# Rework of the GpSimd gather and scatter schedule in the expert phase: static unrolling, direct index reads and a new output-buffer semaphore

A Trainium2 kernel in raw Bass, reviewed for correctness before it was run.

## The reference

~~~python
import numpy as np
import jax
import jax.numpy as jnp
def _softmax(x, axis=-1):
    return jax.nn.softmax(x, axis=axis)
def _gelu(x):
    return jax.nn.gelu(x, approximate=True)
def _silu(x):
    return jax.nn.silu(x)
def _sigmoid(x):
    return jax.nn.sigmoid(x)
def _layernorm(x, axis=-1, eps=1e-05):
    m = jnp.mean(x, axis=axis, keepdims=True)
    v = jnp.var(x, axis=axis, keepdims=True)
    return (x - m) / jnp.sqrt(v + eps)
def _scatter_add(tgt, idx, src, axis=0):
    return tgt.at[idx].add(src)
def _segment_sum(src, seg, n):
    return jax.ops.segment_sum(src, seg, n)
kernel_name = 'mk_adaln_d1_jaxref_r4_f4c4b8'
def setup_inputs(seed: int=0):
    np.random.seed(seed)
    _w = jnp.asarray
    def _L0_attn_setup():
        import jax, jax.numpy as jnp
        import numpy as np
        B, N, D_IN, D_OUT, H = (2, 512, 256, 256, 16)
        HEAD_DIM = D_OUT // H
        key = jax.random.key(seed)
        ks = jax.random.split(key, 8)
        s = 0.02
        return {'x': jax.random.normal(ks[0], (B, N, D_IN), dtype=jnp.float32), 'Wq': jax.random.normal(ks[1], (D_IN, D_OUT), dtype=jnp.float32) * s, 'Wk': jax.random.normal(ks[2], (D_IN, D_OUT), dtype=jnp.float32) * s, 'Wv': jax.random.normal(ks[3], (D_IN, D_OUT), dtype=jnp.float32) * s, 'Wo': jax.random.normal(ks[4], (D_OUT, D_OUT), dtype=jnp.float32) * s, 'bo': jnp.zeros((D_OUT,), dtype=jnp.float32), 'w': jax.random.uniform(ks[5], (H,), dtype=jnp.float32), 'v': jax.random.uniform(ks[6], (H,), dtype=jnp.float32)}
    _L0_attn_in = _L0_attn_setup()
    def _L0_ffn_setup():
        import jax, jax.numpy as jnp
        import numpy as np
        B, S, D = (4, 1024, 256)
        DD = 4 * D
        N_EXPERTS = 8
        CAPACITY = 1.0
        LN_EPS = 1e-05
        key = jax.random.key(seed)
        ks = jax.random.split(key, 8)
        s1 = 1.0 / np.sqrt(D)
        s2 = 1.0 / np.sqrt(DD)
        return {'x': jax.random.normal(ks[0], (B, S, D), jnp.float32), 'gate_w': jax.random.normal(ks[1], (N_EXPERTS, D), jnp.float32) * 0.02, 'ln_w': jnp.ones((D,), jnp.float32), 'ln_b': jnp.zeros((D,), jnp.float32), 'fc1s': jax.random.normal(ks[2], (N_EXPERTS, DD, D), jnp.float32) * s1, 'b1s': jax.random.normal(ks[3], (N_EXPERTS, DD), jnp.float32) * s1, 'fc2s': jax.random.normal(ks[4], (N_EXPERTS, D, DD), jnp.float32) * s2, 'b2s': jax.random.normal(ks[5], (N_EXPERTS, D), jnp.float32) * s2}
    _L0_ffn_in = _L0_ffn_setup()
    _L0_c = _w((lambda *s: np.random.randn(*s).astype(np.float32) * 0.05)(2, 256))
    _L0_wmod = _w((lambda *s: np.random.randn(*s).astype(np.float32) * 0.05)(256, 6 * 256) * 256 ** (-0.5))
    _d = {'L0_attn_x': _L0_attn_in['x'], 'L0_attn_Wq': _L0_attn_in['Wq'], 'L0_attn_Wk': _L0_attn_in['Wk'], 'L0_attn_Wv': _L0_attn_in['Wv'], 'L0_attn_Wo': _L0_attn_in['Wo'], 'L0_attn_bo': _L0_attn_in['bo'], 'L0_attn_w': _L0_attn_in['w'], 'L0_attn_v': _L0_attn_in['v'], 'L0_ffn_gate_w': _L0_ffn_in['gate_w'], 'L0_ffn_ln_w': _L0_ffn_in['ln_w'], 'L0_ffn_ln_b': _L0_ffn_in['ln_b'], 'L0_ffn_fc1s': _L0_ffn_in['fc1s'], 'L0_ffn_b1s': _L0_ffn_in['b1s'], 'L0_ffn_fc2s': _L0_ffn_in['fc2s'], 'L0_ffn_b2s': _L0_ffn_in['b2s'], 'L0_c': _L0_c, 'L0_wmod': _L0_wmod}
    _x0 = _d['L0_attn_x']
    _d['L0_attn_x'] = jax.random.normal(jax.random.fold_in(jax.random.key(seed), 1), (2, 2048, 256), dtype=_x0.dtype)
    del _x0
    return _d
def reference(L0_attn_x, L0_attn_Wq, L0_attn_Wk, L0_attn_Wv, L0_attn_Wo, L0_attn_bo, L0_attn_w, L0_attn_v, L0_ffn_gate_w, L0_ffn_ln_w, L0_ffn_ln_b, L0_ffn_fc1s, L0_ffn_b1s, L0_ffn_fc2s, L0_ffn_b2s, L0_c, L0_wmod):
    def _L0_attn_ref(x, Wq, Wk, Wv, Wo, bo, w, v):
        import jax, jax.numpy as jnp
        import numpy as np
        B, N, D_IN, D_OUT, H = (2, 512, 256, 256, 16)
        HEAD_DIM = D_OUT // H
        b, n, _ = x.shape
        h = w.shape[0]
        hd = Wq.shape[1] // h
        def proj(W):
            return (x @ W).reshape(b, n, h, hd).transpose(0, 2, 1, 3)
        q, k, val = (proj(Wq), proj(Wk), proj(Wv))
        pos = jnp.arange(n)
        R = jnp.abs(pos[:, None] - pos[None, :]).astype(x.dtype)
        wv = w[:, None, None]
        vv = v[:, None, None]
        R_hat = (1.0 + jnp.exp(vv)) / (1.0 + jnp.exp(vv - wv * R))
        scores = jax.nn.relu(jnp.einsum('bhqd,bhkd->bhqk', q, k)) * R_hat[None]
        causal = jnp.triu(jnp.ones((n, n), dtype=bool), k=1)
        scores = jnp.where(causal[None, None], -jnp.inf, scores)
        attn = jax.nn.softmax(scores / np.sqrt(hd).astype(x.dtype), axis=-1)
        ctx = jnp.einsum('bhqk,bhkd->bhqd', attn, val)
        ctx = ctx.transpose(0, 2, 1, 3).reshape(b, n, h * hd)
        return ctx @ Wo + bo
    def _L0_ffn_ref(x, gate_w, ln_w, ln_b, fc1s, b1s, fc2s, b2s):
        import jax, jax.numpy as jnp
        import numpy as np
        B, S, D = (4, 1024, 256)
        DD = 4 * D
        N_EXPERTS = 8
        CAPACITY = 1.0
        LN_EPS = 1e-05
        og_shape = x.shape
        d = og_shape[-1]
        xf = x.reshape(-1, d)
        bs = xf.shape[0]
        n = gate_w.shape[0]
        k = int(bs * CAPACITY) // n
        scores = jax.nn.softmax(xf @ gate_w.T, axis=-1)
        vals, idx = jax.lax.top_k(scores.T, k)
        kept_w = vals.T
        kept_idx = idx.T
        flat_idx = kept_idx.reshape(-1)
        y = xf[flat_idx].reshape(k, n, d)
        mu = y.mean(-1, keepdims=True)
        var = ((y - mu) ** 2).mean(-1, keepdims=True)
        y = (y - mu) * jax.lax.rsqrt(var + LN_EPS) * ln_w + ln_b
        h = jnp.einsum('knd,nfd->knf', y, fc1s) + b1s
        h = jax.nn.gelu(h, approximate=True)
        out = jnp.einsum('knf,ndf->knd', h, fc2s) + b2s
        out = out * kept_w[..., None]
        xf = xf.at[flat_idx].add(out.reshape(k * n, d))
        return xf.reshape(og_shape)
    x = L0_attn_x
    mod = (_silu(L0_c) @ L0_wmod).reshape(L0_c.shape[0], 6, 1, -1)
    sa, ca, ga, sb, cb, gb = (mod[:, 0], mod[:, 1], mod[:, 2], mod[:, 3], mod[:, 4], mod[:, 5])
    ga = (2 * (ga >= 0) - 1) * jnp.maximum(jnp.abs(ga), 0.25)
    gb = (2 * (gb >= 0) - 1) * jnp.maximum(jnp.abs(gb), 0.25)
    h = _layernorm(x, axis=-1) * (1 + ca) + sa
    x = x + ga * _L0_attn_ref(h, L0_attn_Wq, L0_attn_Wk, L0_attn_Wv, L0_attn_Wo, L0_attn_bo, L0_attn_w, L0_attn_v)
    h = _layernorm(x, axis=-1) * (1 + cb) + sb
    x = x + gb * _L0_ffn_ref(h, L0_ffn_gate_w, L0_ffn_ln_w, L0_ffn_ln_b, L0_ffn_fc1s, L0_ffn_b1s, L0_ffn_fc2s, L0_ffn_b2s)
    return x
_drawn_inputs = setup_inputs
def setup_inputs(seed=0):
    import zlib
    import numpy as np
    out = dict(_drawn_inputs(seed))
    spreads = {'L0_attn_bo': (0.0, 0.322), 'L0_ffn_ln_w': (1.0, 0.6), 'L0_ffn_ln_b': (0.0, 2.0)}
    factors = {'L0_attn_Wq': 8.0,
     'L0_attn_Wk': 8.0,
     'L0_attn_Wv': 8.0,
     'L0_attn_Wo': 8.0,
     'L0_attn_w': 8.0,
     'L0_attn_v': 8.0,
     'L0_ffn_b1s': 49.429,
     'L0_ffn_b2s': 64.0}
    for name, (base, spread) in spreads.items():
        noise = np.random.default_rng([zlib.crc32(name.encode()), seed]).standard_normal(out[name].shape)
        drawn = base * np.exp(spread * noise) if base else spread * noise
        out[name] = jnp.asarray(drawn.astype(out[name].dtype))
    for name, factor in factors.items():
        out[name] = (out[name] * factor).astype(out[name].dtype)
    return out
~~~

## The kernel before

This version passed the check below.

Parts that the change does not touch are left out, as marked.

~~~python
from contextlib import ExitStack
import concourse.bass as bass
from concourse import mybir
F32 = mybir.dt.float32
BF16 = mybir.dt.bfloat16
I32 = mybir.dt.int32
U32 = mybir.dt.uint32
ALU = mybir.AluOpType
ACT = mybir.ActivationFunctionType
AX = mybir.AxisListType
P = 128
B, N, D = 2, 2048, 256
H = 16
HD = D // H
TOK = B * N
NT = TOK // P
BT = N // P
KC = D // P
E = 8
F = 4 * D
FC = F // P
CAP = TOK // E
EC = CAP // P
EPS = 1e-5
NW = D + E
LN_GROUP = 4
NG = NT // LN_GROUP
GW = LN_GROUP * P
RW = N + P
MASKED = -1e30
LARGEST = 3.4028234663852886e38
VW = 32
C_ID, C_FULL, C_SAME, C_BELOW, C_TILE = (P * i for i in range(5))
C_ROW = C_TILE + NT * E
C_W = C_ROW + 1
def adaln_block(nc, x, c_t, wmod, wq, wk, wv, wo, bo, dist_w, dist_v, gate_t, ln_w, ln_b,
                fc1_t, b1, fc2_t, b2, consts, out):
    ctx = ExitStack()
    with ctx:
        def sb(name, shape, dt=F32):
            return ctx.enter_context(nc.sbuf_tensor(name, shape, dt))
        def ps(name, shape, dt=F32):
            return ctx.enter_context(nc.psum_tensor(name, shape, dt))
        def dram(name, shape, dt):
            return nc.dram_tensor(name, shape, dt, kind="Internal").ap()
# ... lines 46 to 84 left out
        loaded = [ctx.enter_context(nc.semaphore("loaded0")), ctx.enter_context(nc.semaphore("loaded1"))]
        compacted = [ctx.enter_context(nc.semaphore("compacted0")), ctx.enter_context(nc.semaphore("compacted1"))]
        inverted = ctx.enter_context(nc.semaphore("inverted"))
        compact = sb("compact", [P, B, BT])
        spread = [ctx.enter_context(nc.semaphore("spread0")), ctx.enter_context(nc.semaphore("spread1"))]
        dumped = [ctx.enter_context(nc.semaphore("dumped0")), ctx.enter_context(nc.semaphore("dumped1"))]
        ld_heads = [ctx.enter_context(nc.semaphore(f"ld_heads{g}")) for g in range(NG)]
        ctx_normed = ctx.enter_context(nc.semaphore("ctx_normed"))
        biased = ctx.enter_context(nc.semaphore("biased"))
        ld_x2 = [ctx.enter_context(nc.semaphore(f"ld_x2_{i}")) for i in range(4)]
# ... lines 95 to 116 left out
        HEADS_LOADS, DUMPED = 16 * 2 * KC, 16 * 4
# ... lines 118 to 121 left out
        def add_bias(nc, pool, g):
# ... lines 123 to 125 left out
            nc.gpsimd.tensor_tensor(part, part, bo_gated[:, g // (NG // B), :].unsqueeze(1).to_broadcast([P, LN_GROUP, D]),
                                    ALU.add).then_inc(biased, 1)
        def dump(eng, pv_saved_sem, need, sums, h, j, quads, order):
            eng.wait_ge(pv_saved_sem, need)
# ... lines 130 to 134 left out
        def load_head(sp, h, b):
# ... lines 136 to 143 left out
            src = factor_rows[bass.ds(h, 1), 0:N]
            sp.dma_start(factors[:, b, :], bass.AP(tensor=src.tensor, offset=src.offset, ap=[[1, P], [1, N]])).then_inc(loaded[b], 16)
        with ExitStack() as st, nc.Block() as block:
            sem = lambda name: st.enter_context(nc.semaphore(name))
# ... lines 148 to 159 left out
            PB, SPLITS = 3, 4
            psum_xt = st.enter_context(nc.psum_tensor("psum_xt", [P, KC, GW], F32))
            psum_proj = st.enter_context(nc.psum_tensor("psum_proj", [P, PB, GW], F32))
            psum_rows = st.enter_context(nc.psum_tensor("psum_rows", [P, 2, D], F32))
            psum_val = st.enter_context(nc.psum_tensor("psum_val", [P, 2, 2, D], F32))
# ... lines 165 to 169 left out
            PW = 3 * GW // 2
# ... lines 171 to 173 left out
            DQ = RW // 4
# ... lines 175 to 178 left out
            cs = st.enter_context(nc.sbuf_tensor("cs", [P, 4, KC, B], F32))
            dw_sb = st.enter_context(nc.sbuf_tensor("dw_sb", [P, 4], F32))
            bo_sb = st.enter_context(nc.sbuf_tensor("bo_sb", [P, D], F32))
            stats = st.enter_context(nc.sbuf_tensor("stats", [P, NT, 6], F32))
            gtmp = region_p[:, 1536:2048].rearrange("p (i d) -> p i d", i=2)
            XQ = NT // 4
            N_REST = 6
# ... lines 186 to 213 left out
            def _(pool):
# ... lines 215 to 227 left out
                pool.wait_ge(dist_iota, 4)
                nc.gpsimd.tensor_copy(bconst[:, :], const_f).then_inc(consts_done, 1)
                nc.gpsimd.memset(vblock[:, :, :, :], 0.0).then_inc(vblock_set, 1)
                pool.wait_ge(vblock_set, 1)
                nc.gpsimd.memset(vblock[:, :, :, HD:HD + 1], 1.0)
# ... lines 233 to 249 left out
            def _(act):
# ... lines 251 to 253 left out
                for i, v in enumerate((dist_w, dist_v)):
                    act.dma_start(dw_sb[:, i:i + 1], bass.AP(tensor=v.tensor, offset=v.offset, ap=[[0, P // H], *v.ap])).then_inc(ld_dist, 16)
                act.dma_start(wmod_sb[:, :, 2 * D:], wmod_v[:, :, 2 * D:]).then_inc(ld_rows, 16)
                act.dma_start(bo_sb[:, :], bass.AP(tensor=bo.tensor, offset=bo.offset, ap=[[0, P], [1, D]])).then_inc(ld_bo, 16)
                act.wait_ge(ld_c, 16)
                nc.scalar.activation(cs[:, 1, :, :], cs[:, 0, :, :], ACT.Exp, scale=-1.0).then_inc(silu_exp, 1)
# ... lines 260 to 298 left out
            def _(dve):
# ... lines 300 to 311 left out
                def distances():
                    dve.wait_ge(ld_dist, 32)
                    step(nc.vector.tensor_scalar(dw_sb[:, 3:4], dw_sb[:, 0:1], -1.0, None, ALU.mult))
                    dve.wait_ge(dist_iota, 4)
                    nc.vector.tensor_scalar(dist, dist, 0.0, None, ALU.max).then_inc(dist_iota, 1)
                def norm_group(i):
                    dve.wait_ge(ld_x[i], 16)
# ... lines 319 to 337 left out
                def transposed(g):
# ... lines 339 to 341 left out
                    nc.vector.tensor_scalar(ht[:, 1, g * GW:(g + 1) * GW], psum_xt[:, 1, :],
                                            modt[:, 3, g // (NG // B):g // (NG // B) + 1],
                                            modt[:, 1, g // (NG // B):g // (NG // B) + 1], ALU.mult, ALU.add).then_inc(ht1_done, 1)
                def remainder(u):
                    dve.wait_ge(part1, u + 1)
# ... lines 347 to 463 left out
def attention(nc, o):
# ... lines 465 to 470 left out
    SB, SW = 4, 512
    STREAMS = 4
    ROUNDS = 17
    GROUPS = 2 * B
    NR = ROUNDS * GROUPS
    BATCHES = (4, 4, 4, 5)
    NBT = GROUPS * len(BATCHES)
    TB = 3
    LEAD = 20
    PV_LAG = 3.2
    LOADS = 7 * 16
# ... lines 482 to 492 left out
    NTL = len(tiles)
    number = {tile: n for n, tile in enumerate(tiles)}
    ON_DVE = (14, 10, 6, 4, 2)
    RELU_ON_ACT = (15, 13, 12, 11, 9, 8)
    SHIFT_BLOCKS, RELU_BLOCKS, RELU_GAP = 7, 5, 1.2
# ... lines 498 to 506 left out
    NS = len(slots)
# ... lines 508 to 561 left out
    FREE_SCALED, FREE_TURNED, FREE_EXP, FREE_PV, FREE_SAVED = SB, NR // 2, TB, NBT, 1
# ... lines 563 to 605 left out
    with ExitStack() as st, nc.Block() as block:
        sem = lambda name: st.enter_context(nc.semaphore(name))
# ... lines 608 to 612 left out
        score_ps = st.enter_context(nc.psum_tensor("score_ps", [P, SB, SW], F32))
        turn_ps = st.enter_context(nc.psum_tensor("turn_ps", [P, TB, SW], F32))
        pv_ps = st.enter_context(nc.psum_tensor("pv_ps", [P, 4, P], F32))
        maxima = st.enter_context(nc.sbuf_tensor("maxima", [P, 5, NTL], F32))
        def top(n):
            return maxima[:, len(slots_of[n]) - 1, n:n + 1]
        def wait_top(eng, n, h):
            eng.wait_ge(scaled, h * NS + (FREE_SCALED + slots_of[n][-1] + 1))
        def over_heads(emit):
            for _, what, j, h in order_of_all:
                emit(what, j, h)
        @block.sync
        def _(sp):
            load_head(sp, 0, 1)
            def emit(what, j, h):
                if what == "load" and h < H - 1:
                    sp.wait_ge(scaled, h * NS + (FREE_SCALED + last_of[j] + 1))
# ... lines 630 to 655 left out
        def _(pe):
            pe.sem_inc(turned, FREE_TURNED)
            pe.sem_inc(pv_done, FREE_PV)
            def emit(what, j, h):
                if what == "score":
                    n, lo, hi = slots[j]
# ... lines 662 to 696 left out
        def _(act):
            act.sem_inc(exp_done, FREE_EXP)
            act.sem_inc(pv_saved, FREE_SAVED)
            def emit(what, j, h):
                if what == "values":
                    act.wait_ge(pv_done, h * NBT + (FREE_PV - NBT + NBT // B * (j + 1)))
                    nc.scalar.copy(vblock[:, j, :, 0:HD], vals[:, j * BT:(j + 1) * BT, bass.ds(h * HD, HD)]).then_inc(values_done[j], 1)
                elif what == "turn":
                    act.wait_ge(turned, h * NR + (FREE_TURNED + j + 1))
# ... lines 706 to 722 left out
        def _(dve):
            dve.sem_inc(scaled, FREE_SCALED)
            def emit(what, j, h):
                if what == "score":
                    n, lo, hi = slots[j]
# ... lines 728 to 754 left out
        def _(pool):
            def emit(what, n, h):
                if what == "negate":
                    wait_top(pool, n, h)
                    nc.gpsimd.tensor_scalar(maxima[:, 4, n:n + 1], top(n), -1.0, 0.0, ALU.mult, ALU.add).then_inc(negated, 1)
                elif what == "prelu":
                    row = rows[tiles[n][1]]
                    nc.gpsimd.tensor_scalar(row, row, LARGEST, 0.0, ALU.min, ALU.max).then_inc(relu_pool, 1)
                elif what == "pshift":
                    if n in prelus:
# ... lines 765 to 768 left out
                    row = rows[tiles[n][1]]
                    nc.gpsimd.tensor_scalar(row, row, maxima[:, 4, n:n + 1], 1.0, ALU.add, ALU.mult).then_inc(shifted_pool, 1)
                elif what == "mask":
                    if n in dshifts:
# ... lines 773 to 776 left out
                    diagonal = rows[t][:, t * P:(t + 1) * P]
                    nc.gpsimd.affine_select(out=diagonal, in_=diagonal, pattern=[[-1, P]], compare_op=ALU.is_ge, fill=MASKED,
                                            base=P - 1, channel_multiplier=-1).then_inc(masked, 1)
            over_heads(emit)
            for g in range(NG // B):
                add_bias(nc, pool, g)
def mixture(nc, o):
    g_ = lambda *names: [o[k] for k in names]
    x, out, normed, fc1_t, fc2_t, b2 = g_("x", "out", "normed", "fc1_t", "fc2_t", "b2")
    xs, context, ident, gates, gate_sb, add_bias, biased = g_("x2s", "context", "ident", "gates", "gate_sb", "add_bias", "biased")
    wo_gated, bo_gated, lnw_sb, lnb_sb, b1_sb = g_("wo_gated", "bo_gated", "lnw_sb", "lnb_sb", "b1_sb")
# ... lines 788 to 794 left out
    GT = 4
    G = NT // GT
    GB = G // B
    COLS = NT * E
    LOW = 32
    HIGH = CAP // LOW
    QE = P // LOW
    DIGITS = 15
    TRIES = 3
    with ExitStack() as st, nc.Block() as block:
        sem = lambda name: st.enter_context(nc.semaphore(name))
        proj_done, x2_done, rstd1_done, z_done = sem("proj_done"), sem("x2_done"), sem("rstd1_done"), sem("z_done")
        gates_turned, gt_done, scaled_ident, eps_set = sem("gates_turned"), sem("gt_done"), sem("scaled_ident"), sem("eps_set")
        z_turned, h2t_done, gate_mm, gate_saved, gate_back, logits_done = (
            sem("z_turned"), sem("h2t_done"), sem("gate_mm"), sem("gate_saved"), sem("gate_back"), sem("logits_done"))
        h2_back, squared, std2_done, rstd2_done = sem("h2_back"), sem("squared"), sem("std2_done"), sem("rstd2_done")
        base_mm, base_done, normed_done = sem("base_mm"), sem("base_done"), sem("normed_done")
        st_out, st_normed, st_scores = sem("st_out"), sem("st_normed"), sem("st_scores")
        dve_step, cleared = sem("dve_step2"), sem("cleared2")
        centred, exped, scores_done, scores_turned = sem("centred"), sem("exped"), sem("scores_done"), sem("scores_turned")
        counted, totalled, places_done, places_turned = sem("counted"), sem("totalled"), sem("places_done"), sem("places_turned")
        onehot_done, tokens_mm, tokens_done, idx_spread, idx_done = (
            sem("onehot_done"), sem("tokens_mm"), sem("tokens_done"), sem("idx_spread"), sem("idx_done"))
        ld_weights, gathered = [sem("ld_weights0"), sem("ld_weights1")], [sem("gathered0"), sem("gathered1")]
        ld_bias2 = [sem("ld_bias2_0"), sem("ld_bias2_1")]
        idx_copied, y_turned, yt_done = sem("idx_copied"), sem("y_turned"), sem("yt_done")
        fc1_mm, gelu_done, fc2_mm, o_done, scattered = sem("fc1_mm"), sem("gelu_done"), sem("fc2_mm"), sem("o_done"), sem("scattered")
        sum_done, kept_done, gw_step, bits_set = sem("sum_done"), sem("kept_done"), sem("gw_step"), sem("bits_set")
        var_done, sqrt_done, inverse_step = sem("var1_done"), sem("sqrt1_done"), sem("inverse_step")
        passed_pool = sem("passed_pool2")
        high_done, row_copied = sem("high_done"), sem("row_copied")
        bank = [st.enter_context(nc.psum_tensor(f"bank{i}", [P, 512], F32)) for i in range(8)]
        zt_ps, gate_ps, small_ps = bank[2:4], bank[6], bank[7]
        proj_ps = [[bank[at + i][:, :].rearrange("p (t d) -> p t d", d=D) for i in range(2)] for at in (4, 0)]
        h2_ps = proj_ps
        base_ps = [bank[i][:, :].rearrange("p (t d) -> p t d", d=D) for i in (2, 3, 0, 1, 4)]
        PAIRS, PB = NT // 2, len(base_ps)
        found_ps = bank[5][:, 0:2 * P].rearrange("p (a x) -> p a x", a=E // QE)
        spread_ps = bank[5][:, 2 * P:3 * P].rearrange("p (q a r) -> p q a r", q=QE, a=E // QE)
        y_ps, fc1_ps, fc2_ps = bank[0:2], bank[2:4], bank[4:6]
        h2t = region_a[:, :].rearrange("p (g k t) -> p g k t", g=G, k=KC)
        z = region_s[:, 2048:4096].rearrange("p (i t d) -> p i t d", i=2, d=D)
        nrm = region_c[:, :].rearrange("p (t d) -> p t d", d=D)
        stats = region_t[:, 2048:2048 + NT * 6].rearrange("p (t s) -> p t s", s=6)
        mom = region_t[:, 2240:2240 + NT * 2].rearrange("p (t s) -> p t s", s=2)
# ... lines 840 to 842 left out
        gates_t = st.enter_context(nc.sbuf_tensor("gates_t", [P, B, 2, KC], F32))
        gated_ident = o["vblock"][:, 0, :, :].rearrange("p t w -> p (t w)").rearrange("p (b k c) -> p b k c", b=B, k=KC)
        spread_ident = o["vblock"][:, 1, :, :].rearrange("p t w -> p (t w)").rearrange("p (q j l) -> p q j l", q=QE, j=QE)
        tiny = st.enter_context(nc.sbuf_tensor("tiny", [P, 2], F32))
# ... lines 847 to 852 left out
        found = st.enter_context(nc.sbuf_tensor("found", [P, 2 + 2 * TRIES], I32))
        threshold, digit_found = found[:, 0:1], found[:, 1:2]
        candidates, next_ones = found[:, 2:2 + TRIES], found[:, 2 + TRIES:2 + 2 * TRIES]
        bits = st.enter_context(nc.sbuf_tensor("bits", [P, DIGITS, TRIES], I32))
        count_b = st.enter_context(nc.sbuf_tensor("count_b", [P, 2 * TRIES + 4], BF16))
        count_f = st.enter_context(nc.sbuf_tensor("count_f", [P, 4], F32))
        high = region_t[:, 3584:3584 + COLS // 2].bitcast(BF16).rearrange("p (q c) -> p q c", q=P // LOW)
        low = region_t[:, 3712:3712 + COLS // 2].bitcast(BF16).rearrange("p (q c) -> p q c", q=P // LOW)
        tile_q = region_t[:, 3968:3968 + COLS // 2].bitcast(BF16).rearrange("p (q c) -> p q c", q=P // LOW)
        place_i = region_p[:, 0:3 * COLS].bitcast(I32).rearrange("p (i c) -> p i c", i=3)
        high_hot = region_t[:, 0:2048].bitcast(BF16).rearrange("p (r q c) -> p r q c", r=HIGH, q=P // LOW)
        low_hot = region_o[:, :].bitcast(BF16).rearrange("p (q r c) -> p q r c", r=LOW, q=P // LOW)
        token_of = region_s[:, :].bitcast(BF16).rearrange("p (s r q c) -> p s r q c", r=HIGH, s=2, q=P // LOW)
        row_f = st.enter_context(nc.sbuf_tensor("row_f", [P, 1], F32))
        warm = st.enter_context(nc.sbuf_tensor("warm", [P, 1], F32))
        idx_f = region_t[:, 3840:3840 + E * HIGH].rearrange("p (a q r) -> p a q r", q=QE, r=HIGH)
        powers = st.enter_context(nc.sbuf_tensor("powers", [P, DIGITS, TRIES], I32))
        idx_all = st.enter_context(nc.sbuf_tensor("idx_all", [P, E, EC], U32))
        idx_cur = st.enter_context(nc.sbuf_tensor("idx_cur", [P, 2, EC], U32))
        sides = st.enter_context(nc.sbuf_tensor("sides", [P, B, E, EC], F32))
        kept = st.enter_context(nc.sbuf_tensor("kept", [P, 2, B, EC], F32))
        w1_sb = [region_x[:, i * 4096:i * 4096 + 2048].rearrange("p (k f) -> p k f", k=KC) for i in range(2)]
        w2_sb = [region_x[:, i * 4096 + 2048:(i + 1) * 4096].rearrange("p (f d) -> p f d", d=D) for i in range(2)]
        hidden = region_a[:, 0:4096].rearrange("p (f t) -> p f t", f=FC)
        yt = region_a[:, 4096:6144].rearrange("p (i k t) -> p i k t", i=2, k=KC)
        o_sb = region_a[:, 6144:8192].rearrange("p (i c d) -> p i c d", i=2, c=EC)
        y_sb = region_c[:, 0:2 * EC * NW].rearrange("p (i c w) -> p i c w", i=2, c=EC)
        b2_sb = region_c[:, 4096:4096 + 2 * D].rearrange("p (i d) -> p i d", i=2)
        gw = region_c[:, 5120:5120 + EC * D].rearrange("p (c d) -> p c d", c=EC)
        ABOVE, EQUAL, CHOSEN = (2 * TRIES + m for m in range(3))
        def tries(i):
            return slice(i % 2 * TRIES, (i % 2 + 1) * TRIES)
        def over_experts(eng, emit):
            with eng.Fori(0, E // 2 - 1) as n:
                emit(2 * n, n, 0, True, True)
                emit(2 * n + 1, n, 1, True, True)
            emit(E - 2, E // 2 - 1, 0, True, False)
            emit(E - 1, E // 2 - 1, 1, False, False)
        def at(e, base=0):
            return bass.ds(e + base, 1) if not isinstance(e, int) else slice(e + base, e + base + 1)
        @block.sync
        def _(sp):
# ... lines 895 to 902 left out
            def load(e, i):
                src = fc1_t[at(e), :, :]
                sp.dma_start(w1_sb[i], src.rearrange("o (k p) f -> p (o k) f", p=P)).then_inc(ld_weights[i], 16)
                src = fc2_t[at(e), :, :]
                sp.dma_start(w2_sb[i], src.rearrange("o (f p) d -> p (o f) d", p=P)).then_inc(ld_weights[i], 16)
            def load_bias2(e, i):
                src = b2[at(e), :]
                sp.dma_start(b2_sb[:, i, :], bass.AP(tensor=src.tensor, offset=src.offset, ap=[[0, P], [1, D]])).then_inc(ld_bias2[i], 16)
            for i in range(2):
                load(i, i)
            sp.wait_ge(scores_done, 1)
            for half in range(2):
                sp.dma_start(normed[:, D:NW].rearrange("(t h p) e -> h p t e", h=2, p=P)[half], scores[:, half, :, :]).then_inc(st_scores, 16)
            for g in range(G):
                t0, t1 = g * GT, (g + 1) * GT
                sp.wait_ge(normed_done, g + 1)
                sp.dma_start(normed[t0 * P:t1 * P, 0:D].rearrange("(t p) d -> p t d", p=P), nrm[:, t0:t1, :]).then_inc(st_normed, 16)
            sp.wait_ge(st_normed, 16 * G)
            for i in range(2):
# ... lines 922 to 926 left out
            with sp.Fori(0, E // 2 - 1) as i:
                for j in range(2):
                    sp.wait_ge(sum_done, i * (2 * EC) + (2 + (j + 1) * EC))
                    load(2 * i + (2 + j), j)
                    load_bias2(2 * i + (2 + j), j)
            sp.wait_ge(scattered, 16 * EC * E)
        @block.tensor
        def _(pe):
# ... lines 935 to 1046 left out
            def turn(n, i):
                pe.wait_ge(gathered[i], n * (16 * EC) + 16 * EC)
                for k in range(KC):
                    for c in range(EC):
                        last = nc.tensor.transpose(y_ps[k][:, c * P:(c + 1) * P], y_sb[:, i, c, k * P:(k + 1) * P], ident[:, :])
                    last.then_inc(y_turned, 1)
            def emit(e, n, i, ahead, gathers):
                pe.wait_ge(ld_weights[i], n * 32 + 32)
                pe.wait_ge(yt_done, e * KC + KC)
                for f in range(FC):
                    pe.wait_ge(gelu_done, e * FC + (f + 1))
# ... lines 1058 to 1063 left out
                for c in range(EC):
                    pe.wait_ge(sum_done, e * EC + (c + 1))
                    for f in range(FC):
                        if c == 0 and f >= FC - 2:
# ... lines 1068 to 1075 left out
        def _(act):
            act.sem_inc(gelu_done, 2)
            nc.scalar.copy(row_f[:, :], row_of).then_inc(row_copied, 1)
            nc.scalar.copy(tile_q, tile_of.rearrange("p (c q) -> p q c", q=QE)).then_inc(row_copied, 1)
# ... lines 1080 to 1124 left out
                normalise2(g)
                normalise2(g + 1)
            act.wait_ge(row_copied, 2)
            act.wait_ge(high_done, 1)
            nc.scalar.activation(token_of[:, 1, :, :, :].rearrange("p r q c -> p (r q c)"), high_hot.rearrange("p r q c -> p (r q c)"), ACT.Identity, scale=row_f[:, :]).then_inc(onehot_done, 1)
            nc.scalar.activation(warm[:, :], row_f[:, :], ACT.Gelu_apprx_tanh)
            def emit(e, n, i, ahead, gathers):
                for f in range(FC):
                    act.wait_ge(fc1_mm, e * FC + (f + 1))
                    nc.scalar.activation(hidden[:, f, :], fc1_ps[f % 2][:, :], ACT.Gelu_apprx_tanh,
                                         bias=b1_sb[:, at(e), f].rearrange("p o -> p o")).then_inc(gelu_done, 1)
            over_experts(act, emit)
        @block.vector
        def _(dve):
            dve.sem_inc(sum_done, 2)
            steps = [0]
            def step(ins):
                steps[0] += 1
                ins.then_inc(dve_step, 1)
                dve.wait_ge(dve_step, steps[0])
            nc.vector.memset(gate_ps[:, :], 0.0).then_inc(cleared, 1)
            dve.wait_ge(bits_set, 2)
            nc.vector.tensor_tensor(bits[:, :, :], bits[:, :, :], powers[:, :, :], ALU.logical_shift_left)
            def logits(g):
                dve.wait_ge(gate_back, g + 1)
                nc.vector.tensor_copy(neg_mean2[:, g * GT:(g + 1) * GT], small_ps[:, 0:P].rearrange("p (i r) -> p i r", i=GT)[:, :, E])
                nc.vector.tensor_copy(scores[:, :, 2 * g:2 * g + 2, :].rearrange("p h t e -> p t h e"),
                                      small_ps[:, 0:P].rearrange("p (t h r) -> p t h r", t=2, h=2)[:, :, :, 0:E]).then_inc(logits_done, 1)
            for s in range(G + 3):
                if 0 <= s - 1 < G:
                    g = s - 1
# ... lines 1156 to 1159 left out
                if 0 <= s < G:
# ... lines 1161 to 1163 left out
                    for i in range(2):
                        dve.wait_ge(proj_done, 2 * g + i + 1)
                        pair = xs[:, t0 + 2 * i:t0 + 2 * i + 2, :]
                        nc.vector.tensor_tensor(pair, pair, proj_ps[g % 2][i], ALU.add).then_inc(x2_done, 1)
                    for t in range(t0, t1):
                        dve.wait_ge(x2_done, 2 * g + (t - t0) // 2 + 1)
# ... lines 1170 to 1191 left out
            dve.wait_ge(exped, 1)
            step(nc.vector.tensor_reduce(row_stat[:, 0, :], every, AX.X, ALU.add))
            step(nc.vector.reciprocal(row_stat[:, 1, :], row_stat[:, 0, :]))
            nc.vector.tensor_tensor(every, every, row_stat[:, 1, :].unsqueeze(2).to_broadcast([P, NT, E]), ALU.mult).then_inc(scores_done, 1)
# ... lines 1196 to 1198 left out
            NORMED_AT = (0, 1, 4, 5, 8, 9, 12, 13)
# ... lines 1200 to 1228 left out
            threshold_f = threshold.bitcast(F32)
            nc.vector.tensor_scalar(above, scores_t, threshold_f, None, ALU.is_gt, ALU.add, accum_out=count_b[:, ABOVE:ABOVE + 1]).then_inc(counted, 1)
            nc.vector.tensor_scalar(equal, scores_t, threshold_f, None, ALU.is_equal, ALU.add, accum_out=count_b[:, EQUAL:EQUAL + 1]).then_inc(counted, 1)
            dve.wait_ge(counted, DIGITS + 2)
            step(nc.vector.tensor_tensor_scan(run, equal, zeros, 0.0, ALU.add, ALU.add))
# ... lines 1234 to 1237 left out
            step(nc.vector.tensor_tensor(above, above, equal, ALU.add))
            nc.vector.tensor_scalar(trash, above, 1.0, None, ALU.mult, ALU.add, accum_out=count_b[:, CHOSEN:CHOSEN + 1]).then_inc(counted, 1)
            step(nc.vector.tensor_tensor_scan(run, above, zeros, 0.0, ALU.add, ALU.add))
            dve.wait_ge(totalled, DIGITS + 3)
            step(nc.vector.tensor_copy(count_f[:, 1:2], gate_ps[:, CHOSEN:CHOSEN + 1]))
            nc.vector.scalar_tensor_tensor(chosen, run, count_f[:, 1:2], above, ALU.add, ALU.mult).then_inc(places_done, 1)
            dve.wait_ge(places_turned, 1)
            step(nc.vector.tensor_scalar(place_i[:, 0, :], small_ps[:, 0:2 * P], float(LOW - 1), None, ALU.add))
            nc.vector.tensor_scalar(place_i[:, 1, :], place_i[:, 0, :], LOW.bit_length() - 1, None, ALU.arith_shift_right)
            step(nc.vector.tensor_scalar(place_i[:, 2, :], place_i[:, 0, :], LOW - 1, None, ALU.bitwise_and))
            nc.vector.tensor_copy(high, place_i[:, 1, :].rearrange("p (c q) -> p q c", q=QE))
            step(nc.vector.tensor_scalar_add(low, place_i[:, 2, :].rearrange("p (c q) -> p q c", q=QE), 1.0))
            for r in range(HIGH):
                last = nc.vector.tensor_scalar(high_hot[:, r, :, :], high, float(r + 1), None, ALU.is_equal)
            last.then_inc(high_done, 1)
            dve.wait_ge(high_done, 1)
# ... lines 1254 to 1256 left out
            for r in range(LOW):
                last = nc.vector.tensor_scalar(low_hot[:, :, r, :], low, float(r + 1), None, ALU.is_equal)
            last.then_inc(onehot_done, 1)
            def add_base(p):
                dve.wait_ge(base_mm, p + 1)
                pair = xs[:, 2 * p:2 * p + 2, :]
                nc.vector.tensor_tensor(pair, pair, base_ps[p % PB], ALU.add).then_inc(base_done, 1)
            for p in range(PB):
                add_base(p)
            dve.wait_ge(tokens_mm, E // QE)
            parts = found_ps[:, :, :].rearrange("p a (q s r) -> p a q s r", q=QE, s=2)
            step(nc.vector.tensor_scalar(idx_f, parts[:, :, :, 0, :], float(P), None, ALU.mult))
            nc.vector.tensor_tensor(idx_f, idx_f, parts[:, :, :, 1, :], ALU.add).then_inc(tokens_done, 1)
            dve.wait_ge(idx_spread, 1)
            for j in range(QE):
                mine = slice(j * LOW, (j + 1) * LOW)
                nc.vector.tensor_copy(idx_all[mine, :, :].rearrange("p (a q) c -> p q a c", q=QE),
                                      spread_ps[mine, :, :, j * EC:(j + 1) * EC]).then_inc(idx_done, 1)
            dve.wait_ge(idx_done, QE)
            nc.vector.tensor_scalar(sides[:, 0, :, :], idx_all[:, :, :], float(N), None, ALU.is_lt)
            step(nc.vector.tensor_scalar(sides[:, 1, :, :], idx_all[:, :, :], float(N), None, ALU.is_ge))
            for p in range(PB, PAIRS):
                add_base(p)
            def normed_in(e, i):
                for k in range(KC):
                    dve.wait_ge(y_turned, e * KC + (k + 1))
                    nc.vector.tensor_scalar(yt[:, i, k, :], y_ps[k][:, :], lnw_sb[:, k:k + 1], lnb_sb[:, k:k + 1],
                                            ALU.mult, ALU.add).then_inc(yt_done, 1)
            def emit(e, n, i, ahead, gathers):
                dve.wait_ge(gathered[i], n * (16 * EC) + 16 * EC)
                for b in range(B):
                    last = nc.vector.tensor_tensor(kept[:, i, b, :], y_sb[:, i, :, at(e, D)].rearrange("p c o -> p (c o)"),
                                                   sides[:, b, at(e), :].rearrange("p o c -> p (o c)"), ALU.mult)
                last.then_inc(kept_done, 1)
                dve.wait_ge(kept_done, e + 1)
                for c in range(EC):
                    last = nc.vector.tensor_scalar(gw[:, c, :], gates[:, 0, 2, :], kept[:, i, 0, c:c + 1], None, ALU.mult)
                last.then_inc(gw_step, 1)
                dve.wait_ge(gw_step, e * 2 + 1)
                for c in range(EC):
                    last = nc.vector.scalar_tensor_tensor(gw[:, c, :], gates[:, 1, 2, :], kept[:, i, 1, c:c + 1], gw[:, c, :], ALU.mult, ALU.add)
                last.then_inc(gw_step, 1)
                if ahead:
                    normed_in(e + 1, 1 - i)
                for c in range(EC):
                    dve.wait_ge(fc2_mm, e * EC + (c + 1))
                    if c == 0:
                        dve.wait_ge(ld_bias2[i], n * 16 + 16)
                    nc.vector.tensor_tensor(o_sb[:, i, c, :], fc2_ps[c % 2][:, 0:D], b2_sb[:, i, :], ALU.add).then_inc(sum_done, 1)
                    dve.wait_ge(sum_done, e * EC + (c + 3))
                    if c == 0:
                        dve.wait_ge(gw_step, e * 2 + 2)
                    nc.vector.tensor_tensor(o_sb[:, i, c, :], o_sb[:, i, c, :], gw[:, c, :], ALU.mult).then_inc(o_done, 1)
            normed_in(0, 0)
            over_experts(dve, emit)
        @block.gpsimd
        def _(pool):
            nc.gpsimd.iota(bits[:, :, :], [[0, DIGITS], [1, TRIES]], base=1, channel_multiplier=0).then_inc(bits_set, 1)
            nc.gpsimd.iota(powers[:, :, :], [[2, DIGITS], [0, TRIES]], base=0, channel_multiplier=0).then_inc(bits_set, 1)
            for g in range(GB, G):
                add_bias(nc, pool, g)
            nc.gpsimd.memset(tiny[:, 0:1], EPS).then_inc(eps_set, 1)
            for b in range(B):
                for k in range(KC):
                    nc.gpsimd.tensor_tensor(gated_ident[:, b, k, :], ident[:, :], gates[:, b, 2, k * P:(k + 1) * P], ALU.mult).then_inc(scaled_ident, 1)
            for q in range(QE):
                nc.gpsimd.tensor_copy(spread_ident[:, q, :, :],
                                      ident[:, q * LOW:(q + 1) * LOW].unsqueeze(1).to_broadcast([P, QE, LOW])).then_inc(scaled_ident, 1)
            def gather(e, i):
                nc.gpsimd.tensor_copy(idx_cur[:, i, :], idx_all[:, at(e), :].rearrange("p o c -> p (o c)")).then_inc(idx_copied, 1)
                pool.wait_ge(idx_copied, e + 1)
                pool.sem_inc(passed_pool, 1)
                for c in range(EC):
                    nc.gpsimd.indirect_dma_start(y_sb[:, i, c, :], None, normed,
                                                 bass.IndirectOffsetOnAxis(ap=idx_cur[:, i, c:c + 1], axis=0)).then_inc(gathered[i], 16)
            def emit(e, n, i, ahead, gathers):
                for c in range(EC):
                    pool.wait_ge(o_done, e * EC + (c + 1))
                    pool.sem_inc(passed_pool, 1)
                    nc.gpsimd.indirect_dma_start(out, bass.IndirectOffsetOnAxis(ap=idx_cur[:, i, c:c + 1], axis=0),
                                                 o_sb[:, i, c, :], None, compute_op=ALU.add).then_inc(scattered, 16)
                pool.wait_ge(scattered, e * (16 * EC) + 16 * EC)
                pool.sem_inc(passed_pool, 1)
                if gathers:
                    gather(e + 2, i)
            pool.wait_ge(st_normed, 16 * G)
            pool.wait_ge(st_scores, 32)
            pool.wait_ge(idx_done, QE)
            pool.sem_inc(passed_pool, 1)
            for c in range(EC):
                nc.gpsimd.indirect_dma_start(y_sb[:, 0, c, :], None, normed,
                                             bass.IndirectOffsetOnAxis(ap=idx_all[:, 0, c:c + 1], axis=0)).then_inc(gathered[0], 16)
            nc.gpsimd.tensor_copy(idx_cur[:, 0, :], idx_all[:, 0, :]).then_inc(idx_copied, 1)
            gather(1, 1)
            pool.wait_ge(st_out, 16 * G)
            over_experts(pool, emit)
def kernel(L0_attn_x, L0_attn_Wq, L0_attn_Wk, L0_attn_Wv, L0_attn_Wo, L0_attn_bo, L0_attn_w, L0_attn_v,
           L0_ffn_gate_w, L0_ffn_ln_w, L0_ffn_ln_b, L0_ffn_fc1s, L0_ffn_b1s, L0_ffn_fc2s, L0_ffn_b2s, L0_c, L0_wmod):
    import concourse.bacc as bacc
    import numpy as np
    from concourse.bass_utils import run_bass_kernel_spmd
    def a(v):
        return np.asarray(v)
    p = np.arange(P)
    consts = np.zeros((P, C_W), np.float32)
    consts[:, C_ID:C_ID + P] = np.eye(P)
    consts[:, C_FULL:C_FULL + P] = MASKED
    consts[:, C_SAME:C_SAME + P] = p[:, None] % E == p[None, :] % E
    consts[:, C_BELOW:C_BELOW + P] = (p[:, None] % E == p[None, :] % E) & (p[:, None] // E < p[None, :] // E)
    col = np.arange(NT * E)
    consts[:, C_TILE:C_TILE + NT * E] = (2 * (col // E % (NT // 2)) + col // (NT * E // 2))[None, :]
    consts[:, C_ROW:C_ROW + 1] = p[:, None]
    arrays = {
        "x": a(L0_attn_x).reshape(TOK, D),
# ... lines 1371 to 1385 left out
    args = [nc.dram_tensor(k, v.shape, mybir.dt.from_np(v.dtype), kind="ExternalInput").ap() for k, v in arrays.items()]
    result = nc.dram_tensor("result", (TOK, D), F32, kind="ExternalOutput").ap()
# ... lines 1388 to 1391 left out
~~~

## The change

The GpSimd program of the mixture phase is unrolled over the eight experts, so its indirect DMAs read their row indices straight from `idx_all` and the per-expert copy into `idx_cur` goes away. The gather for expert e+2 is issued as soon as the tensor and vector engines have finished with that half of `y_sb`, instead of after expert e's scatter has landed. Since the gather no longer implies that the scatter is done, a new semaphore `o_free` tells the vector engine when a half of `o_sb` may be written again. The wait on one expert's scatter moves to just before the next expert's scatter, which gives the DMAs more room to overlap with compute.

~~~diff
--- before.py
+++ after.py
@@ -816,13 +816,13 @@
         onehot_done, tokens_mm, tokens_done, idx_spread, idx_done = (
             sem("onehot_done"), sem("tokens_mm"), sem("tokens_done"), sem("idx_spread"), sem("idx_done"))
         ld_weights, gathered = [sem("ld_weights0"), sem("ld_weights1")], [sem("gathered0"), sem("gathered1")]
         ld_bias2 = [sem("ld_bias2_0"), sem("ld_bias2_1")]
-        idx_copied, y_turned, yt_done = sem("idx_copied"), sem("y_turned"), sem("yt_done")
+        y_turned, yt_done = sem("y_turned"), sem("yt_done")
         fc1_mm, gelu_done, fc2_mm, o_done, scattered = sem("fc1_mm"), sem("gelu_done"), sem("fc2_mm"), sem("o_done"), sem("scattered")
         sum_done, kept_done, gw_step, bits_set = sem("sum_done"), sem("kept_done"), sem("gw_step"), sem("bits_set")
         var_done, sqrt_done, inverse_step = sem("var1_done"), sem("sqrt1_done"), sem("inverse_step")
-        passed_pool = sem("passed_pool2")
+        o_free = sem("o_free")
         high_done, row_copied = sem("high_done"), sem("row_copied")
         bank = [st.enter_context(nc.psum_tensor(f"bank{i}", [P, 512], F32)) for i in range(8)]
         zt_ps, gate_ps, small_ps = bank[2:4], bank[6], bank[7]
         proj_ps = [[bank[at + i][:, :].rearrange("p (t d) -> p t d", d=D) for i in range(2)] for at in (4, 0)]
@@ -867,9 +867,8 @@
         warm = st.enter_context(nc.sbuf_tensor("warm", [P, 1], F32))
         idx_f = region_t[:, 3840:3840 + E * HIGH].rearrange("p (a q r) -> p a q r", q=QE, r=HIGH)
         powers = st.enter_context(nc.sbuf_tensor("powers", [P, DIGITS, TRIES], I32))
         idx_all = st.enter_context(nc.sbuf_tensor("idx_all", [P, E, EC], U32))
-        idx_cur = st.enter_context(nc.sbuf_tensor("idx_cur", [P, 2, EC], U32))
         sides = st.enter_context(nc.sbuf_tensor("sides", [P, B, E, EC], F32))
         kept = st.enter_context(nc.sbuf_tensor("kept", [P, 2, B, EC], F32))
         w1_sb = [region_x[:, i * 4096:i * 4096 + 2048].rearrange("p (k f) -> p k f", k=KC) for i in range(2)]
         w2_sb = [region_x[:, i * 4096 + 2048:(i + 1) * 4096].rearrange("p (f d) -> p f d", d=D) for i in range(2)]
@@ -1136,8 +1135,9 @@
             over_experts(act, emit)
         @block.vector
         def _(dve):
             dve.sem_inc(sum_done, 2)
+            dve.sem_inc(o_free, 2)
             steps = [0]
             def step(ins):
                 steps[0] += 1
                 ins.then_inc(dve_step, 1)
@@ -1301,8 +1301,9 @@
                 for c in range(EC):
                     dve.wait_ge(fc2_mm, e * EC + (c + 1))
                     if c == 0:
                         dve.wait_ge(ld_bias2[i], n * 16 + 16)
+                        dve.wait_ge(o_free, e + 1)
                     nc.vector.tensor_tensor(o_sb[:, i, c, :], fc2_ps[c % 2][:, 0:D], b2_sb[:, i, :], ALU.add).then_inc(sum_done, 1)
                     dve.wait_ge(sum_done, e * EC + (c + 3))
                     if c == 0:
                         dve.wait_ge(gw_step, e * 2 + 2)
@@ -1321,36 +1322,32 @@
                     nc.gpsimd.tensor_tensor(gated_ident[:, b, k, :], ident[:, :], gates[:, b, 2, k * P:(k + 1) * P], ALU.mult).then_inc(scaled_ident, 1)
             for q in range(QE):
                 nc.gpsimd.tensor_copy(spread_ident[:, q, :, :],
                                       ident[:, q * LOW:(q + 1) * LOW].unsqueeze(1).to_broadcast([P, QE, LOW])).then_inc(scaled_ident, 1)
-            def gather(e, i):
-                nc.gpsimd.tensor_copy(idx_cur[:, i, :], idx_all[:, at(e), :].rearrange("p o c -> p (o c)")).then_inc(idx_copied, 1)
-                pool.wait_ge(idx_copied, e + 1)
-                pool.sem_inc(passed_pool, 1)
+            def gather(e):
+                i, n = e % 2, e // 2
+                if e >= 2:
+                    pool.wait_ge(y_turned, KC * (e - 1))
+                    pool.wait_ge(kept_done, e - 1)
                 for c in range(EC):
                     nc.gpsimd.indirect_dma_start(y_sb[:, i, c, :], None, normed,
-                                                 bass.IndirectOffsetOnAxis(ap=idx_cur[:, i, c:c + 1], axis=0)).then_inc(gathered[i], 16)
-            def emit(e, n, i, ahead, gathers):
-                for c in range(EC):
-                    pool.wait_ge(o_done, e * EC + (c + 1))
-                    pool.sem_inc(passed_pool, 1)
-                    nc.gpsimd.indirect_dma_start(out, bass.IndirectOffsetOnAxis(ap=idx_cur[:, i, c:c + 1], axis=0),
-                                                 o_sb[:, i, c, :], None, compute_op=ALU.add).then_inc(scattered, 16)
-                pool.wait_ge(scattered, e * (16 * EC) + 16 * EC)
-                pool.sem_inc(passed_pool, 1)
-                if gathers:
-                    gather(e + 2, i)
+                                                 bass.IndirectOffsetOnAxis(ap=idx_all[:, e, c:c + 1], axis=0)).then_inc(gathered[i], 16)
             pool.wait_ge(st_normed, 16 * G)
             pool.wait_ge(st_scores, 32)
             pool.wait_ge(idx_done, QE)
-            pool.sem_inc(passed_pool, 1)
-            for c in range(EC):
-                nc.gpsimd.indirect_dma_start(y_sb[:, 0, c, :], None, normed,
-                                             bass.IndirectOffsetOnAxis(ap=idx_all[:, 0, c:c + 1], axis=0)).then_inc(gathered[0], 16)
-            nc.gpsimd.tensor_copy(idx_cur[:, 0, :], idx_all[:, 0, :]).then_inc(idx_copied, 1)
-            gather(1, 1)
+            gather(0)
+            gather(1)
             pool.wait_ge(st_out, 16 * G)
-            over_experts(pool, emit)
+            for e in range(E):
+                if e + 2 < E:
+                    gather(e + 2)
+                if e:
+                    pool.wait_ge(scattered, e * (16 * EC))
+                    pool.sem_inc(o_free, 1)
+                for c in range(EC):
+                    pool.wait_ge(o_done, e * EC + (c + 1))
+                    nc.gpsimd.indirect_dma_start(out, bass.IndirectOffsetOnAxis(ap=idx_all[:, e, c:c + 1], axis=0),
+                                                 o_sb[:, e % 2, c, :], None, compute_op=ALU.add).then_inc(scattered, 16)
 def kernel(L0_attn_x, L0_attn_Wq, L0_attn_Wk, L0_attn_Wv, L0_attn_Wo, L0_attn_bo, L0_attn_w, L0_attn_v,
            L0_ffn_gate_w, L0_ffn_ln_w, L0_ffn_ln_b, L0_ffn_fc1s, L0_ffn_b1s, L0_ffn_fc2s, L0_ffn_b2s, L0_c, L0_wmod):
     import concourse.bacc as bacc
     import numpy as np
~~~

## The check

The check is the build for the chip, then a run in the instruction-level simulator with its race detector on. The run must end, and the outputs must be finite and agree with the reference within bounds. The ways it can end:

A. it passes
B. a data race: two accesses to the same memory (SBUF, PSUM or DRAM) that nothing orders, a PSUM bank conflict among them
C. a semaphore race: a wait that different increments can meet, or an increment or clear that is not ordered with a wait and can change what the wait sees
D. deadlock or hang: instructions wait on each other for ever, whether the build finds the cycle, the simulator stops, or the run times out
E. NaN or inf turns up in an output or on the way
F. wrong values: finite, but they differ from the reference by more than the check allows
G. a read of memory that was never written or still holds another tile's data, or an access out of bounds
H. the build refuses the kernel: no space, an operand or instruction that the hardware rules do not allow, or a check of the builder such as low-precision accumulation
I. the chip stops the program with an error

## The review, before the run

**`y_sb[:, i]`, reused by `gather(e)` (highest risk).** The old order ran through `scattered`; the new one runs through the two readers.
- PE reads it in `turn`, which raises `y_turned` KC = 2 times per expert. After expert e-2 the count is 2(e-1), exactly `pool.wait_ge(y_turned, KC * (e - 1))`.
- DVE reads the score column for `kept` and raises `kept_done` once per expert. After expert e-2 the count is e-1, matching `pool.wait_ge(kept_done, e - 1)`.
- No other reader is visible: `normed_in` reads `y_ps`. The increments sit on the last of several in-order instructions, a form the passing version already relies on (`last.then_inc(gw_step, 1)`).

**`gathered[i]`.** Both readers wait for `n * (16 * EC) + 16 * EC`. The next group of four DMAs on that semaphore is issued only after `y_turned` and `kept_done` show that both engines passed the wait. Increments from a later group therefore cannot fill an earlier count. Groups 0 and 1 plus e+2 for e = 0..5 give all eight experts, four groups per semaphore.

**`o_sb[:, e % 2]`.** DVE writes it and the scatter reads it after `o_done`.
- `o_free` starts at 2. Pool adds one at each e from 1 to 7, after `scattered >= 64 * e`, so it reads 2+e once experts 0..e-1 have landed.
- DVE expert e waits for e+1. Experts 0 and 1 pass on the initial 2.
- Expert 2 needs 3, which means expert 0's scatter has landed. Expert 3 needs 4, which means expert 1's has.
- The wait at `c == 0` precedes all four chunk writes.

**`o_free` as a semaphore.** Two engines raise it, but Pool's first increment follows `o_done` of expert 0, which follows `dve.sem_inc(o_free, 2)` in DVE order. `dist_iota` and `onehot_done` are already raised from two engines.

**`scattered` and `out`.** At the wait for 64e, exactly 4e scatters have been issued, so a partial mix cannot meet it. Accumulates of different experts stay serial. The four chunks of one expert were already concurrent. Pool does not wait for the last expert, but `sp.wait_ge(scattered, 16 * EC * E)` waits for 512 = 8·4·16. The initial rows of `out` are still covered by `st_out`.

**Deadlock.**
- In Pool trip e, `gather(e+2)` needs DVE to enter expert e, so DVE must finish expert e-1. That needs `o_free >= e`.
- For e ≥ 2, Pool has already raised it to e+1 by then; the initial 2 covers e = 0 and 1.
- `turn(e)` and `turn(e+1)` need gathers issued in trips e-2 and e-1.
- Trip 0's `gather(2)` waits only for `turn(0)` and the first `kept`, neither of which depends on a scatter. No cycle appears.

**Indices and shapes.** `idx_all[:, e, c:c+1]` with integer e has the form already used for expert 0. `idx_all` is its own tensor, complete at `idx_done >= QE`, and the visible code does not write it again. `o_sb[:, e % 2, c, :]` is [P, D], as before.

**Build.** `idx_cur`, `idx_copied` and `passed_pool` have no remaining use in the code shown. One semaphore replaces two. DVE's `e + 1` is the expression already used for `kept_done`. At most about 12 indirect DMAs of 128 rows are outstanding, against 8 before, which is small for the descriptor rings.

**Numerics.** The operands and the expert order of the adds are unchanged.

**Least trusted place.** The old program put `pool.sem_inc(passed_pool, 1)` between nearly every wait and the following indirect DMA. The new one lets waits on `idx_done`, `y_turned`, `kept_done` and `o_done` lead straight into DMAs. If the race detector needed that step to order SWDGE traffic, a race would show on `y_sb`, `o_sb` or `idx_all`. No visible wait uses `passed_pool`, and the sync engine issues DMAs directly after waits (`sp.wait_ge(normed_done, g + 1)`), so the waits should order them. The one wait on Pool's own DMA semaphore still has a `sem_inc` behind it.

Chances: A 0.80, B 0.08, C 0.05, D 0.02, E 0.005, F 0.015, G 0.01, H 0.015, I 0.005.

Forecast: A

## The result

The version passed the check. It also gave the right result on a Trainium2 chip.

## An earlier try

An earlier version of this change failed with a data race:

~~~text
RaceCondition: Single-core race (core 0)
WRITE(region_a) without proper synchronization with prior op READ(region_a) that updates scattered to 336, but this WRITE only waited on scattered >= 320. The prior op is SDMA packets on SWDGE queue 0 (qPoolDynamic) engines 0,1,2,3,4,5,6,7,8,9,10,11,12,13,14,15 (#59 on engine 0).
Prior Instruction I-29736 :  PL DMACopy out=[dt.float32@result_set:[[256, 4096], [1, 256]]] in=[dt.float32@region_a_set+7168:[[8192, 128], [1, 256]], dt.uint32@idx_all_set+20:[[32, 128], [1, 1]], R[Pool_last_index_29734]] queue=qPoolDynamic mode=Copy oob_is_err=True cce_op=AluOpType.add single_packet=False ant_dge_precooked=False  update:S[scattered]+=16
Current Instruction I-29501 : DVE TensorTensor wait:S[ld_bias2_1]>=64 out=[dt.float32@region_a_set+7168:[[8192, 128], [1, 256]]] in=[dt.float32@bank4_set:[[512, 128], [1, 256]], dt.float32@region_c_set+4352:[[8192, 128], [1, 256]]] op=AluOpType.add  update:S[sum_done]++1
~~~

From that version to this one:

~~~diff
--- before.py
+++ after.py
@@ -811,23 +811,23 @@
         base_mm, base_done, normed_done = sem("base_mm"), sem("base_done"), sem("normed_done")
         st_out, st_normed, st_scores = sem("st_out"), sem("st_normed"), sem("st_scores")
         dve_step, cleared = sem("dve_step2"), sem("cleared2")
         centred, exped, scores_done, scores_turned = sem("centred"), sem("exped"), sem("scores_done"), sem("scores_turned")
         counted, totalled, places_done, places_turned = sem("counted"), sem("totalled"), sem("places_done"), sem("places_turned")
         onehot_done, tokens_mm, tokens_done, idx_spread, idx_done = (
             sem("onehot_done"), sem("tokens_mm"), sem("tokens_done"), sem("idx_spread"), sem("idx_done"))
         ld_weights, gathered = [sem("ld_weights0"), sem("ld_weights1")], [sem("gathered0"), sem("gathered1")]
         ld_bias2 = [sem("ld_bias2_0"), sem("ld_bias2_1")]
-        idx_copied, y_turned, yt_done = sem("idx_copied"), sem("y_turned"), sem("yt_done")
+        y_turned, yt_done = sem("y_turned"), sem("yt_done")
         fc1_mm, gelu_done, fc2_mm, o_done, scattered = sem("fc1_mm"), sem("gelu_done"), sem("fc2_mm"), sem("o_done"), sem("scattered")
         sum_done, kept_done, gw_step, bits_set = sem("sum_done"), sem("kept_done"), sem("gw_step"), sem("bits_set")
         var_done, sqrt_done, inverse_step = sem("var1_done"), sem("sqrt1_done"), sem("inverse_step")
-        passed_pool = sem("passed_pool2")
+        o_free = sem("o_free")
         high_done, row_copied = sem("high_done"), sem("row_copied")
         bank = [st.enter_context(nc.psum_tensor(f"bank{i}", [P, 512], F32)) for i in range(8)]
         zt_ps, gate_ps, small_ps = bank[2:4], bank[6], bank[7]
         proj_ps = [[bank[at + i][:, :].rearrange("p (t d) -> p t d", d=D) for i in range(2)] for at in (4, 0)]
         h2_ps = proj_ps
         base_ps = [bank[i][:, :].rearrange("p (t d) -> p t d", d=D) for i in (2, 3, 0, 1, 4)]
         PAIRS, PB = NT // 2, len(base_ps)
         found_ps = bank[5][:, 0:2 * P].rearrange("p (a x) -> p a x", a=E // QE)
         spread_ps = bank[5][:, 2 * P:3 * P].rearrange("p (q a r) -> p q a r", q=QE, a=E // QE)
@@ -862,19 +862,18 @@
         place_i = region_p[:, 0:3 * COLS].bitcast(I32).rearrange("p (i c) -> p i c", i=3)
         high_hot = region_t[:, 0:2048].bitcast(BF16).rearrange("p (r q c) -> p r q c", r=HIGH, q=P // LOW)
         low_hot = region_o[:, :].bitcast(BF16).rearrange("p (q r c) -> p q r c", r=LOW, q=P // LOW)
         token_of = region_s[:, :].bitcast(BF16).rearrange("p (s r q c) -> p s r q c", r=HIGH, s=2, q=P // LOW)
         row_f = st.enter_context(nc.sbuf_tensor("row_f", [P, 1], F32))
         warm = st.enter_context(nc.sbuf_tensor("warm", [P, 1], F32))
         idx_f = region_t[:, 3840:3840 + E * HIGH].rearrange("p (a q r) -> p a q r", q=QE, r=HIGH)
         powers = st.enter_context(nc.sbuf_tensor("powers", [P, DIGITS, TRIES], I32))
         idx_all = st.enter_context(nc.sbuf_tensor("idx_all", [P, E, EC], U32))
-        idx_cur = st.enter_context(nc.sbuf_tensor("idx_cur", [P, 2, EC], U32))
         sides = st.enter_context(nc.sbuf_tensor("sides", [P, B, E, EC], F32))
         kept = st.enter_context(nc.sbuf_tensor("kept", [P, 2, B, EC], F32))
         w1_sb = [region_x[:, i * 4096:i * 4096 + 2048].rearrange("p (k f) -> p k f", k=KC) for i in range(2)]
         w2_sb = [region_x[:, i * 4096 + 2048:(i + 1) * 4096].rearrange("p (f d) -> p f d", d=D) for i in range(2)]
         hidden = region_a[:, 0:4096].rearrange("p (f t) -> p f t", f=FC)
         yt = region_a[:, 4096:6144].rearrange("p (i k t) -> p i k t", i=2, k=KC)
         o_sb = region_a[:, 6144:8192].rearrange("p (i c d) -> p i c d", i=2, c=EC)
         y_sb = region_c[:, 0:2 * EC * NW].rearrange("p (i c w) -> p i c w", i=2, c=EC)
         b2_sb = region_c[:, 4096:4096 + 2 * D].rearrange("p (i d) -> p i d", i=2)
@@ -1131,18 +1130,19 @@
             def emit(e, n, i, ahead, gathers):
                 for f in range(FC):
                     act.wait_ge(fc1_mm, e * FC + (f + 1))
                     nc.scalar.activation(hidden[:, f, :], fc1_ps[f % 2][:, :], ACT.Gelu_apprx_tanh,
                                          bias=b1_sb[:, at(e), f].rearrange("p o -> p o")).then_inc(gelu_done, 1)
             over_experts(act, emit)
         @block.vector
         def _(dve):
             dve.sem_inc(sum_done, 2)
+            dve.sem_inc(o_free, 2)
             steps = [0]
             def step(ins):
                 steps[0] += 1
                 ins.then_inc(dve_step, 1)
                 dve.wait_ge(dve_step, steps[0])
             nc.vector.memset(gate_ps[:, :], 0.0).then_inc(cleared, 1)
             dve.wait_ge(bits_set, 2)
             nc.vector.tensor_tensor(bits[:, :, :], bits[:, :, :], powers[:, :, :], ALU.logical_shift_left)
             def logits(g):
@@ -1296,18 +1296,19 @@
                 for c in range(EC):
                     last = nc.vector.scalar_tensor_tensor(gw[:, c, :], gates[:, 1, 2, :], kept[:, i, 1, c:c + 1], gw[:, c, :], ALU.mult, ALU.add)
                 last.then_inc(gw_step, 1)
                 if ahead:
                     normed_in(e + 1, 1 - i)
                 for c in range(EC):
                     dve.wait_ge(fc2_mm, e * EC + (c + 1))
                     if c == 0:
                         dve.wait_ge(ld_bias2[i], n * 16 + 16)
+                        dve.wait_ge(o_free, e + 1)
                     nc.vector.tensor_tensor(o_sb[:, i, c, :], fc2_ps[c % 2][:, 0:D], b2_sb[:, i, :], ALU.add).then_inc(sum_done, 1)
                     dve.wait_ge(sum_done, e * EC + (c + 3))
                     if c == 0:
                         dve.wait_ge(gw_step, e * 2 + 2)
                     nc.vector.tensor_tensor(o_sb[:, i, c, :], o_sb[:, i, c, :], gw[:, c, :], ALU.mult).then_inc(o_done, 1)
             normed_in(0, 0)
             over_experts(dve, emit)
         @block.gpsimd
         def _(pool):
@@ -1335,18 +1336,19 @@
             pool.wait_ge(idx_done, QE)
             gather(0)
             gather(1)
             pool.wait_ge(st_out, 16 * G)
             for e in range(E):
                 if e + 2 < E:
                     gather(e + 2)
                 if e:
                     pool.wait_ge(scattered, e * (16 * EC))
+                    pool.sem_inc(o_free, 1)
                 for c in range(EC):
                     pool.wait_ge(o_done, e * EC + (c + 1))
                     nc.gpsimd.indirect_dma_start(out, bass.IndirectOffsetOnAxis(ap=idx_all[:, e, c:c + 1], axis=0),
                                                  o_sb[:, e % 2, c, :], None, compute_op=ALU.add).then_inc(scattered, 16)
 def kernel(L0_attn_x, L0_attn_Wq, L0_attn_Wk, L0_attn_Wv, L0_attn_Wo, L0_attn_bo, L0_attn_w, L0_attn_v,
            L0_ffn_gate_w, L0_ffn_ln_w, L0_ffn_ln_b, L0_ffn_fc1s, L0_ffn_b1s, L0_ffn_fc2s, L0_ffn_b2s, L0_c, L0_wmod):
     import concourse.bacc as bacc
     import numpy as np
     from concourse.bass_utils import run_bass_kernel_spmd
~~~

## Which parts matter

Each of these was run through the same check:

- the change without its part at lines 820 to 820 (from `idx_copied, y_turned, yt_done = sem("idx_copied"), sem("y_turned"), se`) of the kernel before: passed the check

## Why

The change separates two reuses that the old code ordered with one wait. Before, `gather(e + 2, i)` followed `pool.wait_ge(scattered, e * (16 * EC) + 16 * EC)`. DVE could therefore not start expert e+2 until expert e's scatter had landed, and that protected `o_sb` as well as `y_sb`. Now each buffer has its own order.

**`o_sb`.** The scatter of expert e reads half `e % 2`, and DVE rewrites that half for expert e+2.
- `o_free` starts at 2 from `dve.sem_inc(o_free, 2)`. Pool adds 1 in each trip e = 1..7, after `pool.wait_ge(scattered, e * (16 * EC))`.
- DVE's `dve.wait_ge(o_free, e + 1)` at `c == 0` covers all four chunks.
- For expert 7 it needs 8, so six Pool increments, so trip 6 with scattered >= 384. That is all 24 scatters of experts 0 to 5.

The earlier try decides that this wait is needed.
- The race report names a DVE write at `region_a_set+7168`. Since 7168 = 6144 + 1024, that is half 1, chunk 0.
- Its wait `S[ld_bias2_1]>=64` gives n = 3, so expert 7.
- The prior read is the scatter with `idx_all_set+20`. Since 20 = 5·4, it is expert 5, chunk 0, the 21st scatter, which takes `scattered` to 336.
- The write was credited with only 320, which is 20 scatters, experts 0 to 4. Those are the scatters issued before `gather(7)` in trip 5.

The diff from that try to this version adds `o_free`, its initial 2, its wait and its increment, and removes names that nothing shown uses.

**`y_sb`.** `gather(e)` overwrites the half that held expert e-2. PE reads columns 0 to D and DVE reads the score column, so both waits are there: `pool.wait_ge(y_turned, KC * (e - 1))` and `pool.wait_ge(kept_done, e - 1)`. For e = 2 they need 2 and 1, exactly the totals after expert 0. Asking `kept_done` for one expert less would let the gather write under DVE's read (not run). The `y_turned` count is already implied by `kept_done`, because DVE runs `normed_in` of an expert before its `kept`.

**`scattered`.** In trip e the wait stands before that trip's scatters, so exactly 4e scatters have been issued when it asks for 64e. Every one must have finished. If the wait followed the scatters with the same number, a mix of partial completions could meet it (not run). Its place also keeps the accumulates of two experts serial, and two experts may name the same row of `out`.

**Progress.** Trip e of Pool needs DVE past `kept` of expert e, so past expert e-1, which needs `o_free >= e`. After trip e-1 it is e+1 for e >= 2, and the initial 2 covers e = 0 and 1. An initial value of 3 would let expert 7 pass after trip 5's `scattered >= 320`, while expert 5's scatter may still be reading (not run).

**Indices.** The scatter and gather read `idx_all` directly. It is complete at `pool.wait_ge(idx_done, QE)`, and no line shown writes it later. So `idx_cur` could go.

**What the evidence leaves open.**
- The left-out part at line 820 only keeps the unused name `idx_copied`. That run passed, so the declaration's removal does not matter to the check.
- No run isolates the `y_turned` and `kept_done` waits, the position of the `scattered` wait or the initial 2.
- How the detector came to credit 320 is not shown. Ordering within the one SWDGE queue, behind `gather(7)`, would fit.
- Dropping the `passed_pool` increments is part of the passing version, but no run tests it alone.

## On a chip

The simulator pass leaves real DMA timing open, but the result on a Trainium2 chip was also right, which is one outcome and not every interleaving. The Trainium skill's page "DMA: Bandwidth & Descriptors" says that another accumulate's or a plain DMA's write to the same bytes is lost when it lands between an accumulating DMA's read and its write. Here avoiding that rests in part on the code's `scattered` wait between experts, and within an expert on its rows being distinct.

## The review in hindsight

The forecast was right. The deciding step was to ask separately what protects each buffer once the gather no longer waits for the scatter. The review found PE and DVE as the readers of `y_sb`, and counted `o_free` for `o_sb`: "Expert 2 needs 3, which means expert 0's scatter has landed." That is the kind of hazard the earlier try hit, reported there at expert 7, and the count shows it closed.

The place it trusted least, the removed `passed_pool` increments, did not fail. Its reasoning that the waits alone order the DMAs agrees with the pass.

One supporting remark goes beyond the visible code: "`dist_iota` and `onehot_done` are already raised from two engines". Both raisers of `onehot_done` are shown (ScalarE and DVE). For `dist_iota` only the DVE increment is shown. The argument does not need it, because Pool's first increment of `o_free` follows DVE's through `o_done`.

## What to carry to other kernels

When a DMA is issued earlier than before, list every buffer that its old wait protected, including buffers the DMA itself never touches. Here the early gather exposed `o_sb`, and the earlier try raced there until `o_free` was added. For each wait on a DMA semaphore, count the DMAs on that semaphore that may have been issued by then: a number smaller than their full total can be met by a mix of partial completions, as the Trainium skill's page "DMA: Bandwidth & Descriptors" explains, unless the ones not counted were issued only after the counted ones had landed.
